# A change to a kernel

A Trainium2 kernel in raw Bass. Each change is traced through the code before it is run; then its result is given, and at the end why.

## The inputs

From the reference program:

~~~python
kernel_name = 'mk_adaln_d1_jaxref_r4_b3b721'
_drawn_inputs = setup_inputs
def setup_inputs(seed: int=0):
    np.random.seed(seed)
    _w = jnp.asarray
    def _L0_attn_setup():
        import jax, jax.numpy as jnp
        import numpy as np
        NUM_HEADS = 16
        NEG = -1000000000.0
        def _split_heads(t, h):
            *lead, s, hd = t.shape
            return jnp.swapaxes(t.reshape(*lead, s, h, hd // h), -3, -2)
        key = jax.random.key(seed)
        ks = jax.random.split(key, 5)
        B, S, D = (4, 512, 256)
        scale = 1.0 / np.sqrt(D)
        return {'x': jax.random.normal(ks[0], (B, S, D), dtype=jnp.float32), 'WQ': jax.random.normal(ks[1], (D, D), dtype=jnp.float32) * scale, 'WK': jax.random.normal(ks[2], (D, D), dtype=jnp.float32) * scale, 'WV': jax.random.normal(ks[3], (D, D), dtype=jnp.float32) * scale, 'WO': jax.random.normal(ks[4], (D, D), dtype=jnp.float32) * scale}
    _L0_attn_in = _L0_attn_setup()
    def _L0_ffn_setup():
        import jax, jax.numpy as jnp
        import numpy as np
        NUM_GEMMS = 8
        HIDDEN = 256
        INTER = 1024
        key = jax.random.key(seed)
        k_x, k_w1, k_b1, k_w2, k_b2 = jax.random.split(key, 5)
        x = jax.random.normal(k_x, (8, 512, HIDDEN), dtype=jnp.float32)
        s1 = 1.0 / np.sqrt(HIDDEN)
        s2 = 1.0 / np.sqrt(INTER)
        W1 = jax.random.uniform(k_w1, (NUM_GEMMS, INTER, HIDDEN), jnp.float32, -s1, s1)
        b1 = jax.random.uniform(k_b1, (NUM_GEMMS, INTER), jnp.float32, -s1, s1)
        W2 = jax.random.uniform(k_w2, (NUM_GEMMS, HIDDEN, INTER), jnp.float32, -s2, s2)
        b2 = jax.random.uniform(k_b2, (NUM_GEMMS, HIDDEN), jnp.float32, -s2, s2)
        return {'x': x, 'W1': W1, 'b1': b1, 'W2': W2, 'b2': b2}
    _L0_ffn_in = _L0_ffn_setup()
    _L0_c = _w((lambda *s: np.random.randn(*s).astype(np.float32) * 0.05)(16, 256))
    _L0_wmod = _w((lambda *s: np.random.randn(*s).astype(np.float32) * 0.05)(256, 6 * 256) * 256 ** (-0.5))
    _d = {'L0_attn_x': _L0_attn_in['x'], 'L0_attn_WQ': _L0_attn_in['WQ'], 'L0_attn_WK': _L0_attn_in['WK'], 'L0_attn_WV': _L0_attn_in['WV'], 'L0_attn_WO': _L0_attn_in['WO'], 'L0_ffn_W1': _L0_ffn_in['W1'], 'L0_ffn_b1': _L0_ffn_in['b1'], 'L0_ffn_W2': _L0_ffn_in['W2'], 'L0_ffn_b2': _L0_ffn_in['b2'], 'L0_c': _L0_c, 'L0_wmod': _L0_wmod}
    _x0 = _d['L0_attn_x']
    _d['L0_attn_x'] = jax.random.normal(jax.random.fold_in(jax.random.key(seed), 1), (16, 1024, 256), dtype=_x0.dtype)
    del _x0
    return _d
def setup_inputs(seed=0):
    import zlib
    import numpy as np
    out = dict(_drawn_inputs(seed))
    spreads = {}
    factors = {'L0_ffn_b1': 8.0, 'L0_ffn_b2': 8.0}
    for name, (base, spread) in spreads.items():
        noise = np.random.default_rng([zlib.crc32(name.encode()), seed]).standard_normal(out[name].shape)
        drawn = base * np.exp(spread * noise) if base else spread * noise
        out[name] = jnp.asarray(drawn.astype(out[name].dtype))
    for name, factor in factors.items():
        out[name] = (out[name] * factor).astype(out[name].dtype)
    return out
~~~

## The kernel

This version passes the check below. Parts that the changes do not touch are left out, as marked.

~~~python
from contextlib import ExitStack
import concourse.bass as bass
from concourse import mybir
F32 = mybir.dt.float32
BF16 = mybir.dt.bfloat16
ALU = mybir.AluOpType
ACT = mybir.ActivationFunctionType
AX_X = mybir.AxisListType.X
P = 128
STEPS = 48
UNIT = 12
AHEAD = 18
LAG = 2
RING = 4
WO_AT = [8, 9, 10, 11]
AT_AT = [12, 13, 14, 15]
QK_AT = [16, 17, 18, 20, 21, 22, 23, 24]
CT_AT = [25, 26, 27, 28]
FF_AT = [29, 30, 32, 33]
V_AT = [34, 35, 36, 37]
MT_AT = [7, 19, 31, 43]
def exp_step(k):
    c, j = (0, k) if k < 4 else (1, k - 4)
    diagonal = j >= 4 * c
    width = 512 - 128 * (j - 4 * c) if diagonal else 512
    return c, j, width, diagonal
def max_step(k):
    if k < 4:
# ... lines 29 to 33 left out
def adaln_block(nc, x, wq, wk, wv, wo, w1, b1, w2, b2, cT, wmod, out):
    B, S, D = x.shape
    G, O = w1.shape[0], w1.shape[1]
    NT = S // P
    DH = D // P
    KT = O // P
    EPS = 1e-5
    assert (S, D, NT, DH, KT) == (1024, 256, 8, 2, 8) and B == 2 * G
    qk_dram = nc.dram_tensor("qk_parts", [B, 2, 3, D, S], BF16, kind="Internal").ap()
    nmax_dram = nc.dram_tensor("nmax_parts", [B, 4, 3, 32, P], BF16, kind="Internal").ap()
    den_dram = nc.dram_tensor("denominators", [B, 4, 4, S], F32, kind="Internal").ap()
    rden_dram = nc.dram_tensor("reciprocals", [B, 4, 4, S], F32, kind="Internal").ap()
    gate_dram = nc.dram_tensor("gates", [B, 3 * D], F32, kind="Internal").ap()
    ff_dram = nc.dram_tensor("ff_product", [B, P, DH, D], F32, kind="Internal").ap()
    with ExitStack() as ctx:
        def sb(name, shape, dt=F32):
            return ctx.enter_context(nc.sbuf_tensor(name, shape, dt))
        def ps(name, shape):
            return ctx.enter_context(nc.psum_tensor(name, shape, F32))
        def sem(name):
            return ctx.enter_context(nc.semaphore(name))
# ... lines 55 to 57 left out
        xn = sb("xn", [P, NT, D])
        xres = sb("xres", [P, NT, D])
# ... lines 60 to 103 left out
        x_loaded, c_loaded, w12_loaded = sem("x_loaded"), sem("c_loaded"), [sem("w12_loaded0"), sem("w12_loaded1")]
# ... lines 105 to 110 left out
        a_step, a_normed, aT_ps, aT_ev = (sem(n) for n in ("a_step", "a_normed", "aT_ps", "aT_ev"))
# ... lines 112 to 116 left out
        smax_ps, smax_done, mx_joined, mT_ps, nmax_step, nmax_stored, nmax_loaded = (
            sem(n) for n in ("smax_ps", "smax_done", "mx_joined", "mT_ps", "nmax_step", "nmax_stored", "nmax_loaded"))
# ... lines 119 to 127 left out
        def stand_alone(eng):
            eng.sem_inc(waits_met, 1)
        def any_yet(count):
            return not isinstance(count, int) or count > 0
        block = ctx.enter_context(nc.Block())
        @block.sync
        def _(sp):
            def load_stack(b, g):
                for s in range(4):
                    if any_yet(32 * b + (16 if g < 2 else 32)):
                        sp.wait_ge(qk_stored[s], 32 * b + (16 if g < 2 else 32))
                        stand_alone(sp)
                if any_yet(96 * b - 96 + 24 * (g + 1)):
                    sp.wait_ge(sexp_ps, 96 * b - 96 + 24 * (g + 1))
                    stand_alone(sp)
                for r, (qp, kp) in enumerate([(0, 0), (0, 1), (0, 2), (1, 0), (1, 1), (2, 0)]):
                    for stack, m, part in ((q_stack, 0, qp), (k_stack, 1, kp)):
                        sp.dma_start(
                            stack[16 * r:16 * r + 16, g, :, :],
                            qk_dram[b, m, part, 64 * g:64 * g + 64, :].rearrange("(h d) s -> d h s", d=16),
                        ).then_inc(stack_loaded[g], 16)
            def move_maxima(b, g):
                u = 4 * b + g
                sp.wait_ge(nmax_step, 4 * u + 4)
                stand_alone(sp)
                sp.dma_start(nmax_dram[b, g].rearrange("t r q -> r t q"), nmax[:, :, :]).then_inc(nmax_stored, 16)
                sp.wait_ge(nmax_stored, 16 * u + 16)
                stand_alone(sp)
                if any_yet(24 * u - 72):
                    sp.wait_ge(sexp_ps, 24 * u - 72)
                    stand_alone(sp)
                sp.dma_start(
                    q_stack[96:99, g, :, :].rearrange("p h s -> p (h s)"),
                    nmax_dram[b, g].rearrange("t r q -> t (r q)"),
                ).then_inc(nmax_loaded, 16)
            def store_parts(b, i):
                m, oh, half = (i // 2) % 2, i // 4, i % 2
                sp.wait_ge(qk_low, 8 * b + i + 1)
                stand_alone(sp)
                sp.dma_start(
                    qk_dram[b, m, :, P * oh:P * oh + P, 512 * half:512 * half + 512].rearrange("t p s -> p t s"),
                    parts[:, i % 4, :, :],
                ).then_inc(qk_stored[i % 4], 16)
            def move_output(b, g):
                u = 4 * b + g
                sp.wait_ge(o_copied, 2 * u + 2)
                stand_alone(sp)
                sp.dma_start(den_dram[b, g], o_raw[16:P:32, g % 2, :]).then_inc(den_stored, 16)
                if any_yet(4 * b):
                    sp.wait_ge(wo_ps, 4 * b)
                    stand_alone(sp)
                for h in range(4):
                    at = 64 * (g % 2) + 16 * h
                    sp.dma_start(o_num[at:at + 16, g // 2, :], o_raw[32 * h:32 * h + 16, g % 2, :]
                                 ).then_inc(num_moved[g % 2], 16)
                sp.wait_ge(den_stored, 16 * u + 16)
                stand_alone(sp)
                sp.dma_start(den_cols[:, g % 2, :], den_dram[b, g].rearrange("h (p c) -> (h p) c", c=32)
                             ).then_inc(den_loaded, 16)
            def spread_reciprocals(b, g):
                u = 4 * b + g
                sp.wait_ge(inverted, u + 1)
                stand_alone(sp)
                sp.dma_start(rden_dram[b, g].rearrange("h (p c) -> (h p) c", c=32), den_cols[:, g % 2, :]
                             ).then_inc(rden_stored, 16)
                if any_yet(2 * b):
                    sp.wait_ge(divided, 2 * b)
                    stand_alone(sp)
                sp.wait_ge(rden_stored, 16 * u + 16)
                stand_alone(sp)
                for h in range(4):
                    at = 64 * (g % 2) + 16 * h
                    sp.dma_start(o_rden[at:at + 16, g // 2, :], rden_dram[b, g, h].partition_broadcast(16)
                                 ).then_inc(rden_spread[g % 2], 16)
            def load_x(b):
                if any_yet(4 * b):
                    sp.wait_ge(aT_ps, 4 * b)
                    stand_alone(sp)
                if any_yet(4 * b - 8):
                    sp.wait_ge(cT_ps, 4 * b - 8)
                    stand_alone(sp)
                sp.dma_start(xn[:, :, :], x[b].rearrange("(t p) d -> p t d", p=P)).then_inc(x_loaded, 16)
            def load_c(b):
                if any_yet(4 * b):
                    sp.wait_ge(gated, 4 * b)
                    stand_alone(sp)
                if any_yet(8 * b):
                    sp.wait_ge(biased, 8 * b)
                    stand_alone(sp)
                sp.dma_start(gates[:, :], gate_dram[b].partition_broadcast(P)).then_inc(c_loaded, 16)
                if any_yet(4 * b):
                    sp.wait_ge(ff_ps, 4 * b)
                    stand_alone(sp)
                sp.dma_start(ff_gated[:, :, :], ff_dram[b]).then_inc(c_loaded, 16)
                if any_yet(16 * b):
                    sp.wait_ge(out_stored, 16 * b)
                    stand_alone(sp)
                sp.dma_start(xres[:, :, :], x[b].rearrange("(t p) d -> p t d", p=P)).then_inc(c_loaded, 16)
            def store_out(b):
                sp.wait_ge(ff_done, 4 * b + 4)
                stand_alone(sp)
                sp.dma_start(out[b].rearrange("(t p) d -> p t d", p=P), xres[:, :, :]).then_inc(out_stored, 16)
            def row(b, first, last):
                for n in range(STEPS):
                    if n == 0:
                        if not last:
                            load_x(b + 1)
                        if not first:
                            load_c(b - 1)
                            load_stack(b, 3)
                    if n == 2 and not first:
                        move_output(b - 1, 3)
                    if n - 2 in MT_AT:
                        g = MT_AT.index(n - 2) + 1
                        if g < 4 or not last:
                            move_maxima(b + g // 4, g % 4)
                    if n in (14, 26, 38):
                        move_output(b, (n - 14) // 12)
                    if n % 12 == 4:
                        if n > 4:
                            spread_reciprocals(b, n // 12 - 1)
                        elif not first:
                            spread_reciprocals(b - 1, 3)
                    if n - 3 in QK_AT and not last:
                        store_parts(b + 1, QK_AT.index(n - 3))
                    if n in (24, 30, 40) and not last:
                        load_stack(b + 1, (24, 30, 40).index(n))
                    if n == 36 and not first:
                        store_out(b - 1)
            sp.dma_start(c_sb[:, :, :], cT.rearrange("(h p) b -> p h b", p=P)).then_inc(mod_loaded, 16)
            load_x(0)
            sp.dma_start(wmod_sb, wmod.rearrange("(h p) n -> p h n", p=P)).then_inc(mod_loaded, 16)
            for buf, w in ((wq_sb, wq), (wk_sb, wk), (wv_sb, wv), (wo_sb, wo)):
                sp.dma_start(buf[:, :, :], w.rearrange("(h p) n -> p h n", p=P)).then_inc(x0_weights_loaded, 16)
# ... lines 262 to 268 left out
            load_stack(0, 0)
            load_stack(0, 1)
            for i in range(4, 8):
                store_parts(0, i)
            load_stack(0, 2)
            load_stack(0, 3)
            move_maxima(0, 0)
            sp.wait_ge(mod_ps, 10)
            stand_alone(sp)
            sp.wait_ge(gate_stored, 16)
            stand_alone(sp)
            for s in range(2):
                sp.wait_ge(w12_stored[s], 64 * (G // 2))
                stand_alone(sp)
            row(0, True, False)
            with sp.Fori(1, B - 1) as b:
                row(b, False, False)
            row(B - 1, False, True)
            load_c(B - 1)
            move_output(B - 1, 3)
            spread_reciprocals(B - 1, 3)
            store_out(B - 1)
            sp.wait_ge(out_stored, 16 * B)
            stand_alone(sp)
# ... lines 293 to 299 left out
        def _(pe):
            copied, count = mod_ev, 1
            def misc_copied_by(s, value):
                nonlocal copied, count
                copied, count = s, value
            def scores_for_max(b, n, h):
# ... lines 306 to 312 left out
                nc.tensor.matmul(ps_max[:, h % 2, 0:width], q_stack[0:96, g % 4, h, P * t:P * t + P],
                                 k_stack[0:96, g % 4, h, 512 * half:512 * half + width],
                                 start=True, stop=True).then_inc(smax_ps, 1)
            def scores_for_exp(b, n, pair):
                g, k = divmod(n, UNIT)
# ... lines 318 to 344 left out
            def transpose_normed(b, i, normed, ps_sem, ev_sem):
                half, dh = divmod(i, 2)
                pe.wait_ge(normed, 4 * b + 2 * half + 2)
                pe.wait_ge(copied, count)
                misc_copied_by(ev_sem, 4 * b + i + 1)
                for t in range(4):
                    last = nc.tensor.transpose(ps_misc[:, P * t:P * t + P],
                                               xn[:, 4 * half + t, P * dh:P * dh + P], ident[:, :])
                last.then_inc(ps_sem, 1)
# ... lines 354 to 371 left out
            def project_v(b, i):
                pe.wait_ge(aT_ev, 4 * b + 4)
                pe.wait_ge(copied, count)
                misc_copied_by(v_ev, 4 * b + i + 1)
# ... lines 376 to 382 left out
            def feed_forward(b, i):
                pe.wait_ge(cT_ev, 4 * b + 4)
                pe.wait_ge(gated, 4 * b + 4)
                pe.wait_ge(copied, count)
                misc_copied_by(ff_done, 4 * b + i + 1)
                by_token(i, hT_c, ff_gated, ff_ps)
            def maxima_to_rows(b, g):
# ... lines 390 to 393 left out
                nc.tensor.matmul(ps_misc[0:32, 0:P], mx[:, g % 2, :, :].rearrange("p h t -> p (h t)"), ident[:, :],
                                 start=True, stop=True).then_inc(mT_ps, 1)
            def ff_product(i):
                g, what = divmod(i, 3)
# ... lines 398 to 403 left out
                w1t, w2t = w12[:, g % 2, 0], w12[:, g % 2, 1]
                for kt in range(KT):
                    lhs = w1t[:, kt, P * what:P * what + P] if what < 2 else b1_sb[:, g, kt:kt + 1]
                    dst = ps_exp[0:P if what < 2 else 1, i % 4, 0:D]
                    last = nc.tensor.matmul(dst, lhs, w2t[:, kt, :], start=(kt == 0), stop=(kt == KT - 1))
                last.then_inc(w12_ps, 1)
            def row(b, first, last):
                misc_copied_by(nmax_step, 16 * b + 2)
                for n in range(STEPS):
                    ahead = (n + AHEAD) // UNIT < 4 or not last
                    if ahead:
                        scores_for_max(b, n, 0)
                    scores_for_exp(b, n, 0)
                    if ahead:
                        scores_for_max(b, n, 1)
                    if n >= LAG:
                        values(b, n - LAG)
                    elif not first:
                        values(b - 1, n - LAG + STEPS)
                    if ahead:
                        scores_for_max(b, n, 2)
                    scores_for_exp(b, n, 1)
                    if ahead:
                        scores_for_max(b, n, 3)
                    if n in MT_AT:
                        g = MT_AT.index(n) + 1
                        if g < 4 or not last:
                            maxima_to_rows(b + g // 4, g % 4)
                    if not first:
                        if n in WO_AT:
                            project_out(b - 1, WO_AT.index(n))
                        if n in CT_AT:
                            transpose_normed(b - 1, CT_AT.index(n), c_normed, cT_ps, cT_ev)
                        if n in FF_AT:
                            feed_forward(b - 1, FF_AT.index(n))
                    if not last:
                        if n in AT_AT:
                            transpose_normed(b + 1, AT_AT.index(n), a_normed, aT_ps, aT_ev)
                        if n in QK_AT:
                            project_qk(b + 1, QK_AT.index(n))
                        if n in V_AT:
                            project_v(b + 1, V_AT.index(n))
            pe.wait_ge(mod_loaded, 32)
            pe.wait_ge(silu_step, 3)
# ... lines 448 to 472 left out
            for n in range(AHEAD):
                for h in range(4):
                    scores_for_max(0, n - AHEAD, h)
                ff_product(6 + n)
                if n == UNIT + 1:
                    maxima_to_rows(0, 0)
            pe.wait_ge(w12_ev, 2 * G)
            pe.wait_ge(bias_ev, G)
            pe.wait_ge(gate_step, 5)
            pe.wait_ge(ones_ready, 3)
            row(0, True, False)
            with pe.Fori(1, B - 1) as b:
                row(b, False, False)
            row(B - 1, False, True)
            for n in range(STEPS - LAG, STEPS):
                values(B - 1, n)
            for i in range(4):
                project_out(B - 1, i)
            for i in range(4):
                transpose_normed(B - 1, i, c_normed, cT_ps, cT_ev)
# ... lines 493 to 495 left out
        def _(act):
            def exp(b, n, pair):
                width = exp_step(n % UNIT)[2]
                act.wait_ge(sexp_ps, 96 * b + 2 * n + pair + 1)
                if any_yet(48 * b + n - RING + 1):
                    act.wait_ge(pv_done, 48 * b + n - RING + 1)
                nc.scalar.activation(probs[:, n % RING, 2 * pair:2 * pair + 2, 0:width],
                                     ps_exp[:, 2 * pair:2 * pair + 2, 0:width], ACT.Exp,
                                     scale=0.25).then_inc(exp_done, 1)
            def copy_output(b, n):
                g, k = divmod(n, UNIT)
                c = exp_step(k)[0]
                act.wait_ge(pv_done, 48 * b + n + 1)
                if any_yet(128 * b + 64 * (g // 2)):
                    act.wait_ge(num_moved[g % 2], 128 * b + 64 * (g // 2))
                if any_yet(16 * (4 * b + g - 1)):
                    act.wait_ge(den_stored, 16 * (4 * b + g - 1))
                nc.scalar.copy(o_raw[:, g % 2, 512 * c:512 * c + 512], ps_out[:, :]).then_inc(o_copied, 1)
            def modulate(b, i, ps_sem, ev_sem, mod, hT, mod_ready, free, free_at):
                half, dh = divmod(i, 2)
                act.wait_ge(ps_sem, 4 * b + i + 1)
                act.wait_ge(mod_ready, 3 * b + 2)
                for s, value in zip(free, free_at):
                    if any_yet(value):
                        act.wait_ge(s, value)
                nc.scalar.activation(hT[:, dh, 512 * half:512 * half + 512], ps_misc[:, :], ACT.Identity,
                                     scale=mod[:, 1, dh:dh + 1], bias=mod[:, 0, dh:dh + 1]).then_inc(ev_sem, 1)
            def modulate_a(b, i):
                modulate(b, i, aT_ps, aT_ev, mod_a, hT_a, a_step, (v_ps,), (4 * b,))
            def modulate_c(b, i):
                modulate(b, i, cT_ps, cT_ev, mod_c[:, 2:4, :], hT_c, c_step, (ff_ps,), (4 * b,))
            def high_part(b, i):
                act.wait_ge(qk_ps, 8 * b + i + 1)
                if any_yet(32 * b + 16 * (i // 4)):
                    act.wait_ge(qk_stored[i % 4], 32 * b + 16 * (i // 4))
                nc.scalar.copy(parts[:, i % 4, 0, :], ps_misc[:, :]).then_inc(qk_hi, 1)
                if any_yet(8 * b + i - 1):
                    act.wait_ge(qk_low, 8 * b + i - 1)
                nc.scalar.copy(rest[:, i % 2, :], ps_misc[:, :]).then_inc(qk_copied, 1)
            def middle_part(b, i):
                act.wait_ge(qk_rest, 8 * b + i + 1)
                nc.scalar.copy(parts[:, i % 4, 1, :], rest[:, i % 2, :]).then_inc(qk_mid, 1)
            def copy_v(b, i):
                act.wait_ge(v_ps, 4 * b + i + 1)
                if any_yet(4 * b):
                    act.wait_ge(v_copied, 4 * b)
                nc.scalar.copy(v_row[:, 2 * i:2 * i + 2, :],
                               ps_misc[:, :].rearrange("p (t d) -> p t d", t=2)).then_inc(v_ev, 1)
            def row(b, first, last):
                for n in range(STEPS):
                    exp(b, n, 0)
                    if not last:
                        if n - 1 in AT_AT:
                            modulate_a(b + 1, AT_AT.index(n - 1))
                        if n - 2 in QK_AT:
                            middle_part(b + 1, QK_AT.index(n - 2))
                        if n - 1 in QK_AT:
                            high_part(b + 1, QK_AT.index(n - 1))
                        if n - 1 in V_AT:
                            copy_v(b + 1, V_AT.index(n - 1))
                    if not first and n - 1 in CT_AT:
                        modulate_c(b - 1, CT_AT.index(n - 1))
                    exp(b, n, 1)
                    if (n - LAG) % UNIT in (3, 11):
                        if n >= LAG:
                            copy_output(b, n - LAG)
                        elif not first:
                            copy_output(b - 1, n - LAG + STEPS)
            def product_copy(i):
                g, what = divmod(i, 3)
                act.wait_ge(w12_ps, i + 1)
                if any_yet(64 * (g // 2)):
                    act.wait_ge(w12_stored[g % 2], 64 * (g // 2))
                nc.scalar.copy(ff_out[:, g % 2, what, :], ps_exp[:, i % 4, 0:D]).then_inc(w12_ev, 1)
            act.wait_ge(mod_loaded, 32)
            nc.scalar.activation(c_exp[:, :, :], c_sb[:, :, :], ACT.Exp, scale=-1.0).then_inc(cexp_done, 1)
            for i in range(4):
# ... lines 573 to 575 left out
                middle_part(0, i)
            for i in range(4):
                copy_v(0, i)
            for i in range(3 * G):
                if i % 3 < 2:
                    product_copy(i)
            act.wait_ge(w12_ps, 3 * G)
            for s in range(2):
                act.wait_ge(w12_stored[s], 64 * (G // 2))
            row(0, True, False)
            with act.Fori(1, B - 1) as b:
                row(b, False, False)
            row(B - 1, False, True)
            copy_output(B - 1, STEPS - 1)
            for i in range(4):
                modulate_c(B - 1, i)
        @block.vector
        def _(dve):
            def row_max(b, n, h):
# ... lines 595 to 614 left out
            def split_maxima(b, g, part):
                u = 4 * b + g
                m = ps_misc[0:32, 0:P]
                if part == 0:
                    dve.wait_ge(mT_ps, u + 1)
                    if any_yet(16 * u):
                        dve.wait_ge(nmax_stored, 16 * u)
                    nc.vector.tensor_scalar(nmax[:, 0, :], m, -1.0, None, ALU.mult).then_inc(nmax_step, 1)
                    dve.wait_ge(nmax_step, 4 * u + 1)
                    nc.vector.scalar_tensor_tensor(out=nrest[:, :], in0=m, scalar=-1.0, in1=nmax[:, 0, :],
                                                   op0=ALU.mult, op1=ALU.subtract).then_inc(nmax_step, 1)
                elif part == 1:
                    dve.wait_ge(nmax_step, 4 * u + 2)
                    nc.vector.tensor_copy(nmax[:, 1, :], nrest[:, :]).then_inc(nmax_step, 1)
                else:
                    dve.wait_ge(nmax_step, 4 * u + 3)
                    nc.vector.tensor_tensor(nmax[:, 2, :], nrest[:, :], nmax[:, 1, :],
                                            ALU.subtract).then_inc(nmax_step, 1)
            def norm_stats(s, src, i):
                for t in (2 * i, 2 * i + 1):
                    last = nc.vector.bn_stats(stats[:, s, t, :], src[:, t, :])
                if i == 3:
                    last.then_inc(c_step if s else a_step, 1)
            def norm_mean_var(b, s):
                step, mod = (c_step, mod_c) if s else (a_step, mod_a)
                dve.wait_ge(step, 3 * b + 1)
                if any_yet(4 * b):
                    dve.wait_ge(cT_ev if s else aT_ev, 4 * b)
                stand_alone(dve)
                for t in range(NT):
                    nc.vector.bn_aggr(mean_var[:, s, t, :], stats[:, s, t, :])
                nc.vector.tensor_copy(mod[:, :, :], mod_cols[:, b, :, :]).then_inc(step, 1)
            def norm_add_eps(b, s):
                step = c_step if s else a_step
                dve.wait_ge(step, 3 * b + 2)
                nc.vector.tensor_scalar(rstd[:, s, :], mean_var[:, s, :, 1], EPS, None, ALU.add).then_inc(step, 1)
            def norm_apply(b, s, src, i):
                dve.wait_ge(c_rstd if s else a_rstd, b + 1)
                for t in (2 * i, 2 * i + 1):
                    last = nc.vector.tensor_scalar(xn[:, t, :], src[:, t, :], mean_var[:, s, t, 0:1],
                                                   rstd[:, s, t:t + 1], ALU.subtract, ALU.mult)
                last.then_inc(c_normed if s else a_normed, 1)
            def invert(b, g):
                u = 4 * b + g
                dve.wait_ge(den_loaded, 16 * u + 16)
                nc.vector.reciprocal(den_cols[:, g % 2, :], den_cols[:, g % 2, :]).then_inc(inverted, 1)
            def divide(b, dh):
                for s in range(2):
                    dve.wait_ge(num_moved[s], 128 * b + 128)
                    dve.wait_ge(rden_spread[s], 128 * b + 128)
                nc.vector.tensor_tensor(o_num[:, dh, :], o_num[:, dh, :], o_rden[:, dh, :],
                                        ALU.mult).then_inc(divided, 1)
# ... lines 667 to 672 left out
            def attention_residual(b, i):
                dve.wait_ge(c_loaded, 48 * b + 48)
                add_to_residual(wo_ps, 4 * b + i + 1, i, x1_done)
            def feed_forward_residual(b, i):
                dve.wait_ge(biased, 8 * b + 2 * i + 2)
                add_to_residual(ff_ps, 4 * b + i + 1, i, ff_done)
            def row(b, first, last):
                for n in range(STEPS):
                    ahead = (n + AHEAD) // UNIT < 4 or not last
                    if ahead:
                        row_max(b, n, 0)
                        row_max(b, n, 1)
                    if n - 1 in MT_AT and (n - 1 != MT_AT[3] or not last):
                        g = MT_AT.index(n - 1) + 1
                        split_maxima(b + g // 4, g % 4, 0)
                    if not first:
                        if n - 1 in WO_AT:
                            attention_residual(b - 1, WO_AT.index(n - 1))
                        if n - 1 in FF_AT:
                            feed_forward_residual(b - 1, FF_AT.index(n - 1))
                    if ahead:
                        row_max(b, n, 2)
                        row_max(b, n, 3)
                    if n % UNIT == 4:
                        if n > 4:
                            invert(b, n // UNIT - 1)
                        elif not first:
                            invert(b - 1, 3)
                    if n % UNIT == 5 and (n < 36 or not last):
                        g = n // UNIT + 1
                        join_maxima(b + g // 4, g % 4)
                    for part in (1, 2):
                        if n - part in MT_AT and (n - part != MT_AT[3] or not last):
                            g = MT_AT.index(n - part) + 1
                            split_maxima(b + g // 4, g % 4, part)
                    if not last:
                        if 2 <= n < 6:
                            if n == 2:
                                dve.wait_ge(x_loaded, 16 * b + 32)
                            norm_stats(0, xn, n - 2)
                        if n == 6:
                            norm_mean_var(b + 1, 0)
                        if n == 7:
                            norm_add_eps(b + 1, 0)
                        if 9 <= n < 13:
                            norm_apply(b + 1, 0, xn, n - 9)
                    if not first:
                        if n in (6, 7):
                            divide(b - 1, n - 6)
                        if n - 1 in WO_AT:
                            i = WO_AT.index(n - 1)
                            if any_yet(4 * b - 4 + i + 1):
                                dve.wait_ge(x1_done, 4 * b - 4 + i + 1)
                            norm_stats(1, xres, i)
                        if n == 13:
                            norm_mean_var(b - 1, 1)
                        if n == 14:
                            norm_add_eps(b - 1, 1)
                        if 17 <= n < 21:
                            if not last:
                                dve.wait_ge(aT_ps, 4 * b + 8)
                            norm_apply(b - 1, 1, xres, n - 17)
            dve.wait_ge(cexp_done, 1)
            nc.vector.tensor_scalar(c_exp[:, :, :], c_exp[:, :, :], 1.0, None, ALU.add).then_inc(silu_step, 1)
            dve.wait_ge(silu_step, 1)
            nc.vector.reciprocal(c_exp[:, :, :], c_exp[:, :, :]).then_inc(silu_step, 1)
            dve.wait_ge(silu_step, 2)
            nc.vector.tensor_tensor(c_sb[:, :, :], c_sb[:, :, :], c_exp[:, :, :], ALU.mult).then_inc(silu_step, 1)
            dve.wait_ge(x_loaded, 16)
            for i in range(4):
                norm_stats(0, xn, i)
# ... lines 744 to 778 left out
                    bias_product(2 + n // 3)
                if n == UNIT - 1:
                    join_maxima(0, 0)
                if n == UNIT + 2:
                    for part in range(3):
                        split_maxima(0, 0, part)
            row(0, True, False)
            with dve.Fori(1, B - 1) as b:
                row(b, False, False)
            row(B - 1, False, True)
            invert(B - 1, 3)
            divide(B - 1, 0)
            divide(B - 1, 1)
            for i in range(4):
                attention_residual(B - 1, i)
                if any_yet(4 * (B - 1) + i + 1):
# ... lines 795 to 803 left out
        def _(pool):
            def mask(b, n):
                pool.wait_ge(exp_done, 96 * b + 2 * n + 2)
                stand_alone(pool)
                v = probs[:, n % RING, :, 0:P]
                nc.gpsimd.affine_select(out=v, in_=v, compare_op=ALU.is_ge, fill=0.0, base=0,
                                        pattern=[[0, 4], [1, P]], channel_multiplier=-1).then_inc(masked, 1)
            def copy_values(b, g):
                u = 4 * b + g
                pool.wait_ge(v_ev, 4 * b + 4)
                if any_yet(12 * (u - 1)):
                    pool.wait_ge(pv_done, 12 * (u - 1))
                stand_alone(pool)
                nc.gpsimd.tensor_copy(v_ones[:, g % 2, :, :, 0:16],
                                      v_row[:, :, 64 * g:64 * g + 64].rearrange("p t (h d) -> p t h d", h=4)
                                      ).then_inc(v_copied, 1)
            def inverse_root(b, s):
                pool.wait_ge(c_step if s else a_step, 3 * b + 3)
                nc.gpsimd.tensor_tensor(rstd[:, s, :], rstd[:, s, :], exponent[:, :],
                                        ALU.pow).then_inc(c_rstd if s else a_rstd, 1)
            def rest_of_high(b, i):
                pool.wait_ge(qk_hi, 8 * b + i + 1)
                pool.wait_ge(qk_copied, 8 * b + i + 1)
                nc.gpsimd.tensor_tensor(rest[:, i % 2, :], rest[:, i % 2, :], parts[:, i % 4, 0, :],
                                        ALU.subtract).then_inc(qk_rest, 1)
            def low_part(b, i):
                pool.wait_ge(qk_mid, 8 * b + i + 1)
                nc.gpsimd.tensor_tensor(parts[:, i % 4, 2, :], rest[:, i % 2, :], parts[:, i % 4, 1, :],
                                        ALU.subtract).then_inc(qk_low, 1)
            def gate_weights(b, i):
                w, dh = i // 2, i % 2
                pool.wait_ge(c_loaded, 48 * b + 48)
                if any_yet(4 * b):
                    pool.wait_ge(wo_ps, 4 * b)
                src, dst = ((wo_sb, wo_gated), (ff_gated, ff_gated))[w]
                nc.gpsimd.tensor_tensor(dst[:, dh, :], src[:, dh, :], gates[:, D * w:D * w + D],
                                        ALU.mult).then_inc(gated, 1)
            def gate_bias(b):
                pool.wait_ge(gated, 4 * b + 4)
                nc.gpsimd.tensor_tensor(gates[:, 2 * D:3 * D], gates[:, 2 * D:3 * D], gates[:, D:2 * D],
                                        ALU.mult).then_inc(bias_gated, 1)
            def add_bias(b, i):
                pool.wait_ge(bias_gated, b + 1)
                pool.wait_ge(c_normed, 4 * b + i + 1)
                for t in (2 * i, 2 * i + 1):
                    nc.gpsimd.tensor_tensor(xres[:, t, :], xres[:, t, :], gates[:, 2 * D:3 * D],
                                            ALU.add).then_inc(biased, 1)
            def row(b, first, last):
                for n in range(STEPS):
                    if exp_step(n % UNIT)[3]:
                        mask(b, n)
                    if n == 8 and not last:
                        inverse_root(b + 1, 0)
                    if n == 15 and not first:
                        inverse_root(b - 1, 1)
                    if not first:
                        if n in (1, 2, 3, 4):
                            gate_weights(b - 1, n - 1)
                        if n == 6:
                            gate_bias(b - 1)
                        if 20 <= n < 24:
                            add_bias(b - 1, n - 20)
                    if n % UNIT == 4 and (n < 36 or not last):
                        g = n // UNIT + 1
                        copy_values(b + g // 4, g % 4)
                    if not last:
                        if n - 1 in QK_AT:
                            rest_of_high(b + 1, QK_AT.index(n - 1))
                        if n - 2 in QK_AT:
                            low_part(b + 1, QK_AT.index(n - 2))
# ... lines 874 to 876 left out
            nc.gpsimd.memset(causal[:, :], 0.0).then_inc(const_step, 1)
            pool.wait_ge(const_step, 3)
            nc.gpsimd.affine_select(out=ident[:, :], in_=ident[:, :], compare_op=ALU.not_equal, fill=1.0, base=0,
                                    pattern=[[-1, P]], channel_multiplier=1).then_inc(consts_ready, 1)
            nc.gpsimd.affine_select(out=causal[:, 384:512], in_=causal[:, 384:512], compare_op=ALU.is_ge,
                                    fill=-1.0e30, base=0, pattern=[[-1, P]],
                                    channel_multiplier=1).then_inc(consts_ready, 1)
            pool.wait_ge(consts_ready, 2)
            nc.gpsimd.memset(k_stack[96:99, :, :, :], 1.0).then_inc(ones_ready, 1)
            pool.wait_ge(ones_ready, 1)
            for s in range(2):
                nc.gpsimd.memset(v_ones[:, s, :, :, 16:32], 1.0).then_inc(ones_ready, 1)
            def load_w12(g):
                if any_yet(3 * (g - 1)):
                    pool.wait_ge(w12_ps, 3 * (g - 1))
                for m, w in enumerate((w1, w2)):
                    pool.dma_start(w12[:, g % 2, m], w[g].rearrange("(k p) n -> p k n", p=P)
                                   ).then_inc(w12_loaded[g % 2], 16)
            def store_product(g):
                pool.wait_ge(w12_ev, 2 * g + 2)
                pool.wait_ge(bias_ev, g + 1)
                for b in (2 * g, 2 * g + 1):
                    pool.dma_start(ff_dram[b], ff_out[:, g % 2]).then_inc(w12_stored[g % 2], 16)
                    pool.dma_start(gate_dram[b:b + 1, 2 * D:3 * D], bias_row[:, g % 2, :]).then_inc(w12_stored[g % 2], 16)
            load_w12(0)
            load_w12(1)
            inverse_root(0, 0)
            for i in range(8):
                rest_of_high(0, i)
                low_part(0, i)
            copy_values(0, 0)
            for g in range(G):
                store_product(g)
                if g + 2 < G:
                    load_w12(g + 2)
            row(0, True, False)
            with pool.Fori(1, B - 1) as b:
                row(b, False, False)
            row(B - 1, False, True)
            for i in range(4):
                gate_weights(B - 1, i)
            gate_bias(B - 1)
            inverse_root(B - 1, 1)
            for i in range(4):
                add_bias(B - 1, i)
def kernel(L0_attn_x, L0_attn_WQ, L0_attn_WK, L0_attn_WV, L0_attn_WO, L0_ffn_W1, L0_ffn_b1, L0_ffn_W2, L0_ffn_b2,
# ... lines 923 to 943 left out
    for name, a in laid_out.items():
        a = np.ascontiguousarray(a)
        arrays[f"in_{name}"] = a
        args.append(nc.dram_tensor(f"in_{name}", a.shape, mybir.dt.from_np(a.dtype), kind="ExternalInput").ap())
    out = nc.dram_tensor("out_dram", laid_out["x"].shape, F32, kind="ExternalOutput").ap()
# ... lines 949 to 952 left out
~~~

## The check

Each version is built for the chip and then run in the instruction-level simulator with its race detector on. The run must end, and the outputs must be finite and agree with the reference within bounds. A version can fail by a data race, a semaphore race, a deadlock, NaN or inf, wrong values, a read of memory that it has not written, or a refusal by the build. The simulator fills memory that was never written with NaN and refuses most reads of bytes that still belong to an earlier tile. The race detector takes semaphore waits and drains, with what follows from them, as order. Queue order serves between TensorE's matmuls and transposes, except in the row-tile case below; on another engine it does not order a compute instruction's write after an earlier compute instruction's read, whatever the distance. It also counts as data races, when nothing orders them, two engines on one PSUM bank and 32-partition quadrant, reads included; two matmuls from different row tiles of one tiling mode into one bank and quadrant; and two Pool instructions in which different Q7 cores both read or both write the same 16 partitions, the cores being counted from each operand's start partition. A wait on an engine's compute instruction covers its earlier compute instructions. Most reads of SBUF or PSUM bytes last written under another tensor's name are refused, padding included.

## Change 1, to the kernel above

~~~diff
--- before.py
+++ after.py
@@ -12,13 +12,14 @@
 AHEAD = 18
 LAG = 2
 RING = 4
-WO_AT = [8, 9, 10, 11]
-AT_AT = [12, 13, 14, 15]
-QK_AT = [16, 17, 18, 20, 21, 22, 23, 24]
-CT_AT = [25, 26, 27, 28]
-FF_AT = [29, 30, 32, 33]
-V_AT = [34, 35, 36, 37]
+QK_AT = [0, 1, 2, 3, 4, 5, 12, 13]
+WO_AT = [14, 15, 16, 17]
+CT_AT = [22, 23, 24, 25]
+FF_AT = [26, 27, 28, 29]
+V_AT = [38, 39, 40, 41]
+AT_AT = [42, 44, 45, 46]
 MT_AT = [7, 19, 31, 43]
+STATS_A_AT = [30, 31, 32, 35]
 def exp_step(k):
     c, j = (0, k) if k < 4 else (1, k - 4)
     diagonal = j >= 4 * c
@@ -227,11 +228,11 @@
                 sp.wait_ge(ff_done, 4 * b + 4)
                 stand_alone(sp)
                 sp.dma_start(out[b].rearrange("(t p) d -> p t d", p=P), xres[:, :, :]).then_inc(out_stored, 16)
-            def row(b, first, last):
+            def row(b, first, last, two_more):
                 for n in range(STEPS):
+                    if n == 27 and two_more:
+                        load_x(b + 2)
                     if n == 0:
-                        if not last:
-                            load_x(b + 1)
                         if not first:
                             load_c(b - 1)
                             load_stack(b, 3)
@@ -250,9 +251,9 @@
                             spread_reciprocals(b - 1, 3)
                     if n - 3 in QK_AT and not last:
                         store_parts(b + 1, QK_AT.index(n - 3))
-                    if n in (24, 30, 40) and not last:
-                        load_stack(b + 1, (24, 30, 40).index(n))
-                    if n == 36 and not first:
+                    if n in (18, 26, 38) and not last:
+                        load_stack(b + 1, (18, 26, 38).index(n))
+                    if n == 32 and not first:
                         store_out(b - 1)
             sp.dma_start(c_sb[:, :, :], cT.rearrange("(h p) b -> p h b", p=P)).then_inc(mod_loaded, 16)
             load_x(0)
@@ -272,6 +273,7 @@
                 store_parts(0, i)
             load_stack(0, 2)
             load_stack(0, 3)
+            load_x(1)
             move_maxima(0, 0)
             sp.wait_ge(mod_ps, 10)
             stand_alone(sp)
@@ -280,10 +282,11 @@
             for s in range(2):
                 sp.wait_ge(w12_stored[s], 64 * (G // 2))
                 stand_alone(sp)
-            row(0, True, False)
-            with sp.Fori(1, B - 1) as b:
-                row(b, False, False)
-            row(B - 1, False, True)
+            row(0, True, False, True)
+            with sp.Fori(1, B - 2) as b:
+                row(b, False, False, True)
+            row(B - 2, False, False, False)
+            row(B - 1, False, True, False)
             load_c(B - 1)
             move_output(B - 1, 3)
             spread_reciprocals(B - 1, 3)
@@ -407,8 +410,11 @@
                     dst = ps_exp[0:P if what < 2 else 1, i % 4, 0:D]
                     last = nc.tensor.matmul(dst, lhs, w2t[:, kt, :], start=(kt == 0), stop=(kt == KT - 1))
                 last.then_inc(w12_ps, 1)
-            def row(b, first, last):
-                misc_copied_by(nmax_step, 16 * b + 2)
+            def row(b, first, last, two_more):
+                if last:
+                    misc_copied_by(nmax_step, 16 * b + 2)
+                else:
+                    misc_copied_by(aT_ev, 4 * b + 8)
                 for n in range(STEPS):
                     ahead = (n + AHEAD) // UNIT < 4 or not last
                     if ahead:
@@ -436,9 +442,9 @@
                             transpose_normed(b - 1, CT_AT.index(n), c_normed, cT_ps, cT_ev)
                         if n in FF_AT:
                             feed_forward(b - 1, FF_AT.index(n))
+                    if two_more and n in AT_AT:
+                        transpose_normed(b + 2, AT_AT.index(n), a_normed, aT_ps, aT_ev)
                     if not last:
-                        if n in AT_AT:
-                            transpose_normed(b + 1, AT_AT.index(n), a_normed, aT_ps, aT_ev)
                         if n in QK_AT:
                             project_qk(b + 1, QK_AT.index(n))
                         if n in V_AT:
@@ -476,14 +482,17 @@
                 ff_product(6 + n)
                 if n == UNIT + 1:
                     maxima_to_rows(0, 0)
+                if n > UNIT + 1:
+                    transpose_normed(1, n - UNIT - 2, a_normed, aT_ps, aT_ev)
             pe.wait_ge(w12_ev, 2 * G)
             pe.wait_ge(bias_ev, G)
             pe.wait_ge(gate_step, 5)
             pe.wait_ge(ones_ready, 3)
-            row(0, True, False)
-            with pe.Fori(1, B - 1) as b:
-                row(b, False, False)
-            row(B - 1, False, True)
+            row(0, True, False, True)
+            with pe.Fori(1, B - 2) as b:
+                row(b, False, False, True)
+            row(B - 2, False, False, False)
+            row(B - 1, False, True, False)
             for n in range(STEPS - LAG, STEPS):
                 values(B - 1, n)
             for i in range(4):
@@ -541,12 +550,12 @@
                     act.wait_ge(v_copied, 4 * b)
                 nc.scalar.copy(v_row[:, 2 * i:2 * i + 2, :],
                                ps_misc[:, :].rearrange("p (t d) -> p t d", t=2)).then_inc(v_ev, 1)
-            def row(b, first, last):
+            def row(b, first, last, two_more):
                 for n in range(STEPS):
                     exp(b, n, 0)
+                    if two_more and n - 1 in AT_AT:
+                        modulate_a(b + 2, AT_AT.index(n - 1))
                     if not last:
-                        if n - 1 in AT_AT:
-                            modulate_a(b + 1, AT_AT.index(n - 1))
                         if n - 2 in QK_AT:
                             middle_part(b + 1, QK_AT.index(n - 2))
                         if n - 1 in QK_AT:
@@ -579,13 +588,16 @@
             for i in range(3 * G):
                 if i % 3 < 2:
                     product_copy(i)
+                if i >= 6 + UNIT + 2:
+                    modulate_a(1, i - 6 - UNIT - 2)
             act.wait_ge(w12_ps, 3 * G)
             for s in range(2):
                 act.wait_ge(w12_stored[s], 64 * (G // 2))
-            row(0, True, False)
-            with act.Fori(1, B - 1) as b:
-                row(b, False, False)
-            row(B - 1, False, True)
+            row(0, True, False, True)
+            with act.Fori(1, B - 2) as b:
+                row(b, False, False, True)
+            row(B - 2, False, False, False)
+            row(B - 1, False, True, False)
             copy_output(B - 1, STEPS - 1)
             for i in range(4):
                 modulate_c(B - 1, i)
@@ -676,7 +688,7 @@
             def feed_forward_residual(b, i):
                 dve.wait_ge(biased, 8 * b + 2 * i + 2)
                 add_to_residual(ff_ps, 4 * b + i + 1, i, ff_done)
-            def row(b, first, last):
+            def row(b, first, last, two_more):
                 for n in range(STEPS):
                     ahead = (n + AHEAD) // UNIT < 4 or not last
                     if ahead:
@@ -705,17 +717,16 @@
                         if n - part in MT_AT and (n - part != MT_AT[3] or not last):
                             g = MT_AT.index(n - part) + 1
                             split_maxima(b + g // 4, g % 4, part)
-                    if not last:
-                        if 2 <= n < 6:
-                            if n == 2:
-                                dve.wait_ge(x_loaded, 16 * b + 32)
-                            norm_stats(0, xn, n - 2)
-                        if n == 6:
-                            norm_mean_var(b + 1, 0)
-                        if n == 7:
-                            norm_add_eps(b + 1, 0)
-                        if 9 <= n < 13:
-                            norm_apply(b + 1, 0, xn, n - 9)
+                    if two_more:
+                        if n in STATS_A_AT:
+                            if n == STATS_A_AT[0]:
+                                dve.wait_ge(x_loaded, 16 * b + 48)
+                            norm_stats(0, xn, STATS_A_AT.index(n))
+                        if n == 36:
+                            norm_mean_var(b + 2, 0)
+                            norm_add_eps(b + 2, 0)
+                        if 39 <= n < 43:
+                            norm_apply(b + 2, 0, xn, n - 39)
                     if not first:
                         if n in (6, 7):
                             divide(b - 1, n - 6)
@@ -724,14 +735,13 @@
                             if any_yet(4 * b - 4 + i + 1):
                                 dve.wait_ge(x1_done, 4 * b - 4 + i + 1)
                             norm_stats(1, xres, i)
-                        if n == 13:
+                        if n == 19:
                             norm_mean_var(b - 1, 1)
-                        if n == 14:
                             norm_add_eps(b - 1, 1)
-                        if 17 <= n < 21:
+                        if 20 <= n < 24:
                             if not last:
                                 dve.wait_ge(aT_ps, 4 * b + 8)
-                            norm_apply(b - 1, 1, xres, n - 17)
+                            norm_apply(b - 1, 1, xres, n - 20)
             dve.wait_ge(cexp_done, 1)
             nc.vector.tensor_scalar(c_exp[:, :, :], c_exp[:, :, :], 1.0, None, ALU.add).then_inc(silu_step, 1)
             dve.wait_ge(silu_step, 1)
@@ -782,10 +792,20 @@
                 if n == UNIT + 2:
                     for part in range(3):
                         split_maxima(0, 0, part)
-            row(0, True, False)
-            with dve.Fori(1, B - 1) as b:
-                row(b, False, False)
-            row(B - 1, False, True)
+                if n == 4:
+                    dve.wait_ge(x_loaded, 32)
+                if 4 <= n < 8:
+                    norm_stats(0, xn, n - 4)
+                if n == 8:
+                    norm_mean_var(1, 0)
+                    norm_add_eps(1, 0)
+                if 9 <= n < 13:
+                    norm_apply(1, 0, xn, n - 9)
+            row(0, True, False, True)
+            with dve.Fori(1, B - 2) as b:
+                row(b, False, False, True)
+            row(B - 2, False, False, False)
+            row(B - 1, False, True, False)
             invert(B - 1, 3)
             divide(B - 1, 0)
             divide(B - 1, 1)
@@ -848,22 +868,22 @@
                 for t in (2 * i, 2 * i + 1):
                     nc.gpsimd.tensor_tensor(xres[:, t, :], xres[:, t, :], gates[:, 2 * D:3 * D],
                                             ALU.add).then_inc(biased, 1)
-            def row(b, first, last):
+            def row(b, first, last, two_more):
                 for n in range(STEPS):
                     if exp_step(n % UNIT)[3]:
                         mask(b, n)
-                    if n == 8 and not last:
-                        inverse_root(b + 1, 0)
-                    if n == 15 and not first:
-                        inverse_root(b - 1, 1)
+                    if n == 36 and two_more:
+                        inverse_root(b + 2, 0)
                     if not first:
-                        if n in (1, 2, 3, 4):
-                            gate_weights(b - 1, n - 1)
-                        if n == 6:
+                        if 8 <= n < 12:
+                            gate_weights(b - 1, n - 8)
+                        if n == 17:
                             gate_bias(b - 1)
-                        if 20 <= n < 24:
-                            add_bias(b - 1, n - 20)
-                    if n % UNIT == 4 and (n < 36 or not last):
+                        if n == 19:
+                            inverse_root(b - 1, 1)
+                        if 22 <= n < 26:
+                            add_bias(b - 1, n - 22)
+                    if n % UNIT == 6 and (n < 36 or not last):
                         g = n // UNIT + 1
                         copy_values(b + g // 4, g % 4)
                     if not last:
@@ -907,12 +927,15 @@
             copy_values(0, 0)
             for g in range(G):
                 store_product(g)
+                if g == 2:
+                    inverse_root(1, 0)
                 if g + 2 < G:
                     load_w12(g + 2)
-            row(0, True, False)
-            with pool.Fori(1, B - 1) as b:
-                row(b, False, False)
-            row(B - 1, False, True)
+            row(0, True, False, True)
+            with pool.Fori(1, B - 2) as b:
+                row(b, False, False, True)
+            row(B - 2, False, False, False)
+            row(B - 1, False, True, False)
             for i in range(4):
                 gate_weights(B - 1, i)
             gate_bias(B - 1)
~~~

### Trace

1. Hunks in order.
   - Tables: QK, WO, CT, FF, V and AT steps move, and `STATS_A_AT` is new.
   - SP: `load_x(b + 2)` at n=27, `load_stack` at 18/26/38, `store_out` at 32, `load_x(1)` in the prologue, and the loop split into Fori to B-2 plus two rows (xn, x_loaded, q_stack/k_stack, xres).
   - PE: `misc_copied_by(aT_ev, 4 * b + 8)` at row start, transposes of b+2, and prologue transposes of 1 at n=14..17 (ps_misc, xn).
   - ACT: `modulate_a(b + 2)`, plus `modulate_a(1)` among the product copies (hT_a, mod_a).
   - DVE: a-norm of b+2 at 30..42, c-norm at 19..23, and prologue norm of 1 inside its n loop (stats, mean_var, rstd, xn, a_step).
   - Pool: new steps for gate, bias, roots and value copies; prologue `inverse_root(1, 0)` at g == 2 (rstd, a_step, a_rstd).

2. xn reuse in rows. `load_x(b + 2)` waits `aT_ps` 4(b+2) = 4b+8 and `cT_ps` 4(b+2)-8 = 4b.
   - Row 0: aT_ps 8 covers blocks 0 and 1, and the cT wait is skipped.
   - Row 5: aT_ps 28 covers blocks 0..6, and cT_ps 20 covers c blocks 0..4, the last being transposed at n=22..25 of this row.
   - Row 13: aT_ps 60 and cT_ps 52.
   - DVE waits `x_loaded` at 16b+48, which is b+3 loads.
   The refill is ordered behind both readers by these counts.

3. Do the last two rows lose an order on xn now that they carry no load? In row 14 `norm_apply(13, 1, ...)` waits aT_ps >= 64, all the a transposes. In row 15 the aT wait is skipped, but row 14 already took it. Earlier c reads of xn: `norm_mean_var(14, 1)` waits `cT_ev` >= 56, so block 13's transposes are complete before xn is overwritten. Closed by the cT_ev line.

4. a_step bookkeeping. Block 0's norm brings a_step to 3. Block 1: the fourth `norm_stats` gives 4, `norm_mean_var(1, 0)` waits 4 and gives 5, and `norm_add_eps(1, 0)` waits 5 and gives 6. `inverse_root(1, 0)` waits `3 * b + 3` = 6 and gives a_rstd 2. `norm_apply(1, 0, ...)` waits a_rstd 2. Rewriting stats after the earlier bn_aggr is covered by the a_step 2 wait, which follows the aggregations. The counts match; when each engine reaches them is a separate matter.

5. Prologue load. `load_x(1)` waits aT_ps 4 (1*4) and sits behind `load_stack(0, 3)`. For that stack the sexp_ps count is 24*4-96 = 0, so the wait is skipped. It does not depend on DVE's new work at n=4, so x_loaded reaches 32.

6. Where does `inverse_root(1, 0)` sit on Pool? The printed order is `store_product(g)`, then `if g == 2: inverse_root(1, 0)`, then `if g + 2 < G: load_w12(g + 2)`. With B = 16 and G = 8 the trips are:
   - g=0: store 0, load 2.
   - g=1: store 1, load 3.
   - g=2: store 2, wait a_step >= 6, and only then load_w12(4).
   So group 4's weights are not requested until DVE has finished `norm_add_eps(1, 0)`.

7. When does DVE finish it? The added lines put `norm_stats` at n=4..7 and `norm_mean_var(1, 0)` with `norm_add_eps(1, 0)` at n == 8. The head of that loop is left out. It contains `join_maxima(0, 0)` at n == UNIT - 1 = 11, when unit 0's twelve steps must be reduced. That matches the steady row, where the join comes at n%12 == 5, with 5+18 = 23 the last step of unit 1. So row maxima are taken in iteration n for scores n, and arriving at n=8 takes those of n=7.

8. What lets PE issue scores for n=7? The printed loop is four `scores_for_max(0, n - AHEAD, h)`, then `ff_product(6 + n)`. Products by trip:
   - n=0: product 6, group 2.
   - n=3: product 9, group 3.
   - n=5: product 11, group 3.
   - n=6: product 12, and divmod(12, 3) = (4, 0), group 4.
   Product 12 reads `w12[:, 4 % 2, ...]`, slot 0, the bytes that load_w12(4) must bring in over group 2's. The wait inside `ff_product` is in left-out lines, but the passing version gives correct values and no race. Only w12_loaded[0] reports that DMA, so a wait for its third pair, 96, must stand before the read.

9. Could Pool get past the root earlier by another path? store_product(2) needs w12_ev 6 (copies of products 0,1,3,4,6,7) and bias_ev 3, all available by about n=2. Pool therefore arrives early at the a_step wait and stays there. Only `norm_stats`, `norm_mean_var` and `norm_add_eps` increment a_step with s=0, all on DVE. Could DVE pass n=7 without PE? smax_ps comes only from PE matmuls, and PE's queue cannot run n=7's matmuls past product 12: the Trainium skill states that matmuls start and complete in program order, with only weight loads pulled ahead. A second obstacle stands too: `bias_product(2 + n // 3)` is called before the new block within an iteration, and 2 + 8//3 is group 4, whose bias product is 14, if that call falls at n=8.

10. The ring closes:
    - Pool holds load_w12(4) behind a_step >= 6.
    - DVE holds a_step 6 behind the maxima of n=7.
    - PE holds scores n=7 behind product 12.
    - Product 12 needs load_w12(4).
    Final values: a_step 4 at most, w12_loaded[0] at 64, w12_ps at 12. Formerly load_w12(4) followed store_product(2) directly, with no DVE norm between them.

11. Remaining places, briefly. Prologue transposes of 1 at n=14..17 alternate with products in ps_exp, and ACT's `modulate_a(1)` at i=20..23 follows products the PE has issued by then. PE's row start count `aT_ev` 4b+8 names the last ps_misc copy of the preceding row, since AT 46 is the last ps_misc user; row 14 inherits block 15's 64 = 4*14+8. Row 15 names nmax_step 16*15+2, where MT 43 of row 14 was last. Gate, bias and root on Pool keep their count waits. None of these is reached before the ring closes.

12. Weighing. The row-level reuse of xn, rstd and ps_misc is carried by counts. The ring of step 10 lies in the prologue and does not depend on timing, and nothing examined before it shows a race. The forecast is a deadlock: Pool, DVE and PE stall with group 4's weights never requested. The reservation is that the head of DVE's loop and the wait in `ff_product` are unseen, inferred from the join position and from the passing version.

Verdict before the run: it deadlocks (chance of passing: 6 in 100).

### Result

The version deadlocked.

~~~text
DeadlockException: Deadlock detected!
simulate(): machine quiescent with 6 timeline(s) still parked — deadlock:
  Core 0: PE waits for PL, PL waits for DVE, DVE waits for PE.
  The program has branches, so an instruction said to be still to come may never run.
  Core 0: PE is stuck at I-1722 (EventSemaphore, just before kernel.py:411): w12_loaded0 (Sem105) is 64 and must be >= 96. PL I-12521 (DMACopy, kernel.py:913) would add 16, but comes 1 instruction after I-12519, where PL is stuck; 3 more instructions would add to it.
  Core 0: PL is stuck at I-12519 (TensorTensor, kernel.py:842): a_step (Sem123) is 3 and must be >= 6. DVE I-9295 (BNStats, kernel.py:647) would add 1, but comes 13 instructions after I-9283, where DVE is stuck; 8 more instructions would add to it.
  Core 0: DVE is stuck at I-9283 (EventSemaphore, just before kernel.py:615): smax_ps (Sem144) is 28 and must be >= 29. PE I-1732 (Matmult, kernel.py:316) would add 1, but comes 9 instructions after I-1722, where PE is stuck; 739 more instructions would add to it.
  Core 0: SP is stuck at I-172 (EventSemaphore, just before kernel.py:154): nmax_step (Sem148) is 0 and must be >= 4. DVE I-9410 (TensorScalarPtr, kernel.py:634) would add 1, but comes 108 instructions after I-9283, where DVE is stuck; 63 more instructions would add to it.
  Core 0: ACT is stuck at I-7130 (EventSemaphore, just before kernel.py:578): w12_ps (Sem116) is 12 and must be >= 13. PE I-1730 (Matmult, kernel.py:411) would add 1, but comes 8 instructions after I-1722, where PE is stuck; 11 more instructions would add to it.
~~~

## Trying a fix

Steps 6 to 10 found it: `inverse_root(1, 0)` at `g == 2` holds PL at a_step 3 of 6, so w12_loaded0 stays 64 of 96 and smax_ps 28 of 29. The root must follow `load_w12(4)`, yet precede work that needs DVE past n=9; `g == 3` does.

~~~diff
--- before.py
+++ after.py
@@ -928,5 +928,5 @@
             for g in range(G):
                 store_product(g)
-                if g == 2:
+                if g == 3:
                     inverse_root(1, 0)
                 if g + 2 < G:
~~~

Group 4 is now requested before the root, so products 12 to 14 run and DVE reaches n=8. `store_product(3)` needs only w12_ev 8 and bias_ev 4. Holding `load_w12(5)` is harmless: product 15 follows the scores of n=9, and a_step 6 needs only n=8. No count changes. The remaining risk is a row fault that the early deadlock hid, or an unseen wait; the printed row counts appear sound. Chance of passing: 84 in 100.

The patched version deadlocked.

~~~text
DeadlockException: Deadlock detected!
simulate(): machine quiescent with 9 timeline(s) still parked — deadlock:
  Core 0: DVE waits for SP, SP waits for PE, PE waits for DVE.
  The program has branches, so an instruction said to be still to come may never run.
  Core 0: DVE is stuck at I-10454 (Reciprocal, kernel.py:672): den_loaded (Sem161) is 64 and must be >= 80. SP I-478 (DMACopy, kernel.py:186) adds 16 on each pass of its loop, and SP is stuck in that loop at I-606; 12 more instructions would add to it.
  Core 0: SP is stuck at I-606 (EventSemaphore, just before kernel.py:182): wo_ps (Sem166) is 3 and must be >= 4. PE I-3639 (Matmult, kernel.py:371) adds 1 on each pass of its loop, and PE is stuck in that loop at I-3748; 15 more instructions would add to it.
[cut]
~~~

### A second try, on top of the first

The first fault is gone: the run is past the prologue, and a second fault that it hid now shows. The message is cut before PE's line. den_loaded 64 of 80 is u = 4: DVE is in `invert(1, 0)` at n=16 of row 1. SP is in `move_output(1, 0)` from n=14, before `den_cols` is loaded, at wo_ps 3 of 4. Change 1's `WO_AT` issues the fourth `project_out(0, i)` at n=17, formerly n=11. PE cannot get there, as the maxima of n=17 are taken by DVE after its invert. That wait guards only `o_num`. The repair loads the denominators ahead of it; moving `WO_AT` back would undo the schedule. The other printed `move_output` calls meet this count earlier.

~~~diff
--- before.py
+++ after.py
@@ -175,4 +175,8 @@
                 stand_alone(sp)
                 sp.dma_start(den_dram[b, g], o_raw[16:P:32, g % 2, :]).then_inc(den_stored, 16)
+                sp.wait_ge(den_stored, 16 * u + 16)
+                stand_alone(sp)
+                sp.dma_start(den_cols[:, g % 2, :], den_dram[b, g].rearrange("h (p c) -> (h p) c", c=32)
+                             ).then_inc(den_loaded, 16)
                 if any_yet(4 * b):
                     sp.wait_ge(wo_ps, 4 * b)
@@ -182,8 +186,4 @@
                     sp.dma_start(o_num[at:at + 16, g // 2, :], o_raw[32 * h:32 * h + 16, g % 2, :]
                                  ).then_inc(num_moved[g % 2], 16)
-                sp.wait_ge(den_stored, 16 * u + 16)
-                stand_alone(sp)
-                sp.dma_start(den_cols[:, g % 2, :], den_dram[b, g].rearrange("h (p c) -> (h p) c", c=32)
-                             ).then_inc(den_loaded, 16)
             def spread_reciprocals(b, g):
                 u = 4 * b + g
~~~

DVE can now invert at n=16 and reach n=17, PE issues the fourth `project_out`, and SP goes on to move the numerators. The earlier load of `den_cols` stays behind the den_stored wait, and SP's rden_stored wait two units before covers the old contents. `o_num` keeps its wo_ps guard, and no count changes. SP's delay until n=17 holds up only later stores and stack loads. A further hidden row fault remains possible, but the printed waits close. Chance of passing: 80 in 100.

The patched version passed the check.

The passing run confirms both cures: the loop between SP, PE and DVE is open, though nothing was run on a chip. The numerators no longer overlap the `den_stored` wait, and `load_w12(5)` waits for the root. The second forecast's "holds up only later stores and stack loads" is false: the `o_num` moves and `spread_reciprocals(b, 0)` wait too. That PE needs DVE's maxima of n=17, and that the `wo_ps` wait guards only `o_num`, rest on left-out lines; the message itself says only that PE waits for DVE, since PE's own line is cut.

## Why change 1 failed

One rule decides both faults: an instruction held on a semaphore holds those behind it on its queue, so a wait must not stand in front of the work that leads to its own count. Before the change nothing stood between `store_product(2)` and `load_w12(4)`, and `WO_AT` ended at n=11, ahead of the output move at n=14.

The trace missed the second ring. It checked what reuses a buffer, but not that moving a producer past a consumer's step turns a guard already met into a stall. `move_output` stored the denominators in `den_dram` first, but loaded them into `den_cols` only behind the numerators' guard, which that load did not need. DVE's invert needs the denominators alone, so their load can go first with every guard kept.

A chip would hang too; the Trainium skill on debugging hangs names unsatisfiable semaphore waits as a cause.

The trace in hindsight. The forecast of a deadlock was right, and steps 6 to 10 decided it. The message's a_step of 3 agrees with step 10's bound of 4, since the fourth `norm_stats` lies behind the row maxima of n=7.

Steps 7 and 8 rested on left-out lines: the head of DVE's loop and the wait in `ff_product`. The message settles both stalls. Step 9's place for `bias_product` at n=8 stays unseen and was not needed.

The trace followed the rows for reuse of xn and ps_misc, but never set the new `WO_AT` against SP's `wo_ps` wait at n=14, so the second deadlock went unforeseen. The row counts of steps 2, 3 and 11 were first run to the end in the patched version, which passed.

To carry over. When a wait is inserted ahead of other work on an in-order queue, or its producer is moved to a later step, trace what must run to meet it, and check that none of that work stands behind the wait itself, or behind a consumer of the delayed work on any engine. Finding one such ring does not end the search.
